# A change to a kernel

A Trainium2 kernel in raw Bass. Each change is traced through the code before it is run; then its result is given, and at the end why.

## The inputs

From the reference program:

~~~python
kernel_name = 'mk_vit_tower_d4_tok_img768_r4_ed808c'
~~~

The reference program's inputs, by name, type and shape:

~~~text
x: float32 [32, 3, 96, 96]
L0_tok_g1: float32 [36, 768]
L0_tok_W: float32 [192, 768]
L0_tok_b: float32 [192]
L0_tok_g2: float32 [36, 192]
L0_attn_w_qkv: float32 [192, 2304]
L0_attn_scale: float32 [12]
L0_attn_w_out: float32 [768, 192]
L0_attn_b_out: float32 [192]
L0_ffn_w_fc_sh: float32 [192, 192]
L0_ffn_w_proj_sh: float32 [192, 192]
L0_ffn_w1: float32 [8, 192, 192]
L0_ffn_w2: float32 [8, 192, 192]
L0_ffn_router_w: float32 [8, 192]
L0_ffn_balance_bias: float32 [8]
L1_attn_w_qkv: float32 [192, 576]
L1_attn_w_proj: float32 [192, 192]
L1_attn_b_proj: float32 [192]
L1_ffn_in_weight: float32 [768, 192]
L1_ffn_in_bias: float32 [768]
L1_ffn_out_weight: float32 [768, 192]
L2_attn_W_attn: float32 [192, 576]
L2_attn_b_attn: float32 [576]
L2_attn_W_proj: float32 [192, 192]
L2_attn_b_proj: float32 [192]
L2_ffn_gumbel_weights: float32 [3]
L2_ffn_n1l_g: float32 [192]
L2_ffn_n1l_b: float32 [192]
L2_ffn_n1s_g: float32 [192]
L2_ffn_n1s_b: float32 [192]
L2_ffn_w_qkv: float32 [192, 576]
L2_ffn_w_proj: float32 [192, 192]
L2_ffn_b_proj: float32 [192]
L2_ffn_n2l_g: float32 [192]
L2_ffn_n2l_b: float32 [192]
L2_ffn_n2s_g: float32 [192]
L2_ffn_n2s_b: float32 [192]
L2_ffn_w_fc1: float32 [192, 768]
L2_ffn_b_fc1: float32 [768]
L2_ffn_w_fc2: float32 [768, 192]
L2_ffn_b_fc2: float32 [192]
L3_attn_in_proj_w: float32 [16, 768, 192]
L3_attn_conv_w: float32 [16, 384, 1, 4]
L3_attn_conv_b: float32 [16, 384]
L3_attn_x_proj_w: float32 [16, 80, 384]
L3_attn_dt_proj_w: float32 [16, 384, 48]
L3_attn_dt_proj_b: float32 [16, 384]
L3_attn_A_log: float32 [16, 384, 16]
L3_attn_D: float32 [16, 384]
L3_attn_out_proj_w: float32 [16, 192, 384]
L3_attn_norm_w: float32 [16, 192]
L3_attn_final_norm_w: float32 [192]
L3_ffn_enc_w: float32 [192, 64]
L3_ffn_enc_b: float32 [64]
L3_ffn_sw_w: float32 [64, 8]
L3_ffn_sw_b: float32 [8]
L3_ffn_w1: float32 [8, 192, 64]
L3_ffn_b1: float32 [8, 64]
L3_ffn_w2: float32 [8, 64, 192]
L3_ffn_b2: float32 [8, 192]
~~~

## The kernel

This version passes the check below. Parts that the changes do not touch are left out, as marked.

~~~python
from contextlib import ExitStack
import numpy as np
import concourse.bass as bass
from concourse import mybir
F32 = mybir.dt.float32
BF16 = mybir.dt.bfloat16
ALU = mybir.AluOpType
ACT = mybir.ActivationFunctionType
AX = mybir.AxisListType
B = 32
N = 36
C = 192
T = B * N
# ... lines 14 to 19 left out
CH = 384
NCH = T // CH
HALF = T // 2
Q4 = T // 4
# ... lines 24 to 28 left out
LAYERS = 16
DI = 384
JC = DI // 128
ST = 16
DR = 48
# ... lines 34 to 36 left out
        self.sem = nc.alloc_semaphore(name)
        self.base = 0
        self.total = 0
    def at(self, n):
        return n + self.base
# ... lines 42 to 51 left out
def after_first(n):
    return not isinstance(n, int) or n > 0
def bc(ap, shape):
    return ap.broadcast_to(shape)
def build(nc, a, out):
    ctx = ExitStack()
    sig = {}
    def S(name):
        if name not in sig:
            sig[name] = Signal(nc, name)
        return sig[name]
    def sb(stack, name, shape, dt=F32):
        return stack.enter_context(nc.sbuf_tensor(name, shape, dt))
    with ctx:
# ... lines 66 to 68 left out
        ident = sb(ctx, "ident", [128, 128])
# ... lines 70 to 72 left out
        ps = ctx.enter_context(nc.psum_tensor("ps", [128, 8, 512], F32))
        def loaded(group):
            return S("loaded_" + group)
        NB = T // 128
        def layer_norm(src, dst, name, affine=None, loads=(), also_dve=None, also_pool=None):
            with ExitStack() as st:
# ... lines 79 to 82 left out
                mean_ready, centered, squared = S("ln_mean"), S("ln_centered"), S("ln_squared")
                var_ready, std_ready, rstd_ready = S("ln_var"), S("ln_std"), S("ln_rstd")
                rstd_spread, normed = S("ln_rstd_spread"), S("ln_normed")
                with nc.Block() as block:
# ... lines 87 to 96 left out
                    def _(pe):
# ... lines 98 to 110 left out
                        for c in range(NCH):
                            for i in range(NB // NCH):
                                block_of = c * NB // NCH + i
                                last = pe.matmul(ps[:CP, 4 + c, i * 128:(i + 1) * 128],
                                                 bc(rstd[:, block_of:block_of + 1], [128, CP]), ident[:, :],
# ... lines 116 to 118 left out
                    def _(dve):
                        for c in range(NCH):
                            cs = slice(c * CH, (c + 1) * CH)
                            dve.wait_ge(mean_ready.sem, mean_ready.at(c + 1))
                            dve.tensor_tensor(d[:, :, cs], src[:, :, cs], bc(ps[:CP, c:c + 1, :CH], [CP, KC, CH]),
# ... lines 124 to 126 left out
                        for c in range(NCH):
                            cs = slice(c * CH, (c + 1) * CH)
                            dve.wait_ge(rstd_spread.sem, rstd_spread.at(c + 1))
                            dve.tensor_tensor(dst[:, :, cs], d[:, :, cs], bc(ps[:CP, 4 + c:5 + c, :CH], [CP, KC, CH]),
# ... lines 131 to 153 left out
        def attention(name, group, x, wq, wk, wv, mask, out_t, heads16=True, rope=None, select=None):
# ... lines 155 to 166 left out
            with ExitStack() as st:
# ... lines 168 to 185 left out
                x_copied, qk_made, qk_copied = S("at_x_copied"), S("at_qk_made"), S("at_qk_copied")
                se_made, se_copied, scored, maxed = S("at_se_made"), S("at_se_copied"), S("at_scored"), S("at_maxed")
                exped, p_turned, p_copied = S("at_exped"), S("at_p_turned"), S("at_p_copied")
                v_made, v_copied, o_made, recip = S("at_v_made"), S("at_v_copied"), S("at_o_made"), S("at_recip")
                o_scaled, o_turned, o_copied = S("at_o_scaled"), S("at_o_turned"), S("at_o_copied")
                rotated, dropped, moved, capped, scale_set = (
                    S("at_rotated"), S("at_dropped"), S("at_moved"), S("at_capped"), S("at_scale"))
# ... lines 193 to 198 left out
                with nc.Block() as block:
# ... lines 200 to 209 left out
                    def _(pe):
# ... lines 211 to 260 left out
                        def back(t, fronts):
                            pe.wait_ge(exped.sem, exped.at(t + 1))
                            pe.wait_ge(qk_copied.sem, qk_copied.at(fronts))
                            for g in range(3):
                                if g == 2:
                                    pe.wait_ge(p_copied.sem, p_copied.at(3 * t + 1))
                                for i in range(4):
                                    e = 4 * g + i
                                    last = pe.transpose(ps[:TW, 4 + g % 2, i * TW:(i + 1) * TW],
                                                        p[:, e // 3, e % 3, :], ident[:TW, :TW])
# ... lines 271 to 282 left out
                            for i in range(OC):
                                b, col = i // 3, (i % 3) * TW
                                last = pe.transpose(ps[:OP, 6 + b, col:col + TW], o[:, i * OP:(i + 1) * OP],
                                                    ident[:TW, :TW])
# ... lines 287 to 331 left out
                    def _(dve):
                        def front(t):
# ... lines 334 to 362 left out
                            if select is not None:
                                def shift(b0):
                                    dve.tensor_tensor(shifted[:, b0:b0 + 2, :, :],
                                                      bc(se[:, :].unsqueeze(1).unsqueeze(1), [TW, 2, 3, TW]),
# ... lines 367 to 404 left out
                        def back(t):
# ... lines 406 to 412 left out
                            for b in range(nb):
                                hb = H // nb
                                last = dve.tensor_tensor(
                                    o[:, b * hb * D:(b + 1) * hb * D].rearrange("p (h d) -> p h d", d=D),
                                    ps[:TW, 6 + b, :hb * D].rearrange("p (h d) -> p h d", d=D),
                                    bc(rtot[:, b * hb:(b + 1) * hb].unsqueeze(2), [TW, hb, D]), ALU.mult)
# ... lines 419 to 454 left out
        def project(group, src, weight, bias, dst, res, width=CH):
            projected = S("projected")
# ... lines 457 to 479 left out
        with ExitStack() as st:
            masks_f = sb(st, "masks_f", [TW, 4, 3 * TW])
            identity_made = S("identity_made")
            with nc.Block() as block:
# ... lines 484 to 487 left out
                def _(pool):
                    pool.memset(ident[:, :], 0.0).then_inc(identity_made.sem, 1)
# ... lines 490 to 496 left out
                    pool.affine_select(out=ident[:, :], in_=ident[:, :], compare_op=ALU.not_equal, fill=1.0,
                                       base=0, pattern=[[-1, 128]], channel_multiplier=1).then_inc(identity_made.sem, 1)
                @block.scalar
                def _(act):
                    act.wait_ge(identity_made.sem, identity_made.at(2))
                    act.activation(ident_bf[:, :], ident[:TW, :TW], ACT.Copy)
                    act.wait_ge(loaded("const").sem, loaded("const").total)
                    act.activation(masks[:, :, :], masks_f[:, :, :], ACT.Copy)
        def patch_embedding():
            with ExitStack() as st:
# ... lines 507 to 520 left out
                squared, gained, summed, ms_made, root, inv = (S("tok_squared"), S("tok_gained"), S("tok_summed"),
                                                              S("tok_ms"), S("tok_root"), S("tok_inv"))
                embedded, y_done, y_squared, y_gained = S("tok_embedded"), S("tok_y"), S("tok_y_squared"), S("tok_y_gained")
                with nc.Block() as block:
# ... lines 525 to 545 left out
                    def _(pool):
                        pool.wait_ge(loaded("tok").sem, loaded("tok").total)
                        for k in range(6):
                            pool.wait_ge(squared.sem, squared.at(k + 1))
                            v = pT[:, k, :].rearrange("p (b n) -> p b n", n=N)
                            pool.tensor_tensor(v, v, bc(g1[:, k:k + 1, :], [128, B, N]), ALU.mult).then_inc(gained.sem, 1)
# ... lines 552 to 571 left out
                    def _(dve):
# ... lines 573 to 583 left out
                        dve.tensor_copy(rfull.rearrange("p (b n) -> p b n", n=N),
                                        bc(r1[:, :].unsqueeze(2), [CP, B, N])).then_inc(inv.sem, 1)
# ... lines 586 to 598 left out
                        for m in range(KC):
                            v = y[:, m, :].rearrange("p (b n) -> p b n", n=N)
                            last = dve.tensor_tensor(v, v, bc(g2[:, m:m + 1, :], [CP, B, N]), ALU.mult)
# ... lines 602 to 606 left out
                        for m in range(KC):
                            dve.tensor_tensor(h[:, m, :T].rearrange("p (b n) -> p b n", n=N),
                                              y[:, m, :].rearrange("p (b n) -> p b n", n=N),
                                              bc(r2[:, :].unsqueeze(2), [CP, B, N]), ALU.mult)
# ... lines 611 to 625 left out
        def store_output():
            with nc.Block() as block:
                @block.sync
                def _(sp):
                    stored = S("stored")
                    sp.dma_start(out, h[:, :, :T]).then_inc(stored.sem, 16)
                    sp.wait_ge(stored.sem, 16)
        def route(name, group, top_n, logits, balance, comb_t):
            tiles = T // 128
            pad = 8 - top_n
            with ExitStack() as st:
# ... lines 637 to 643 left out
                made, scored, stepped, combined, turned = (S("route_logits"), S("route_scored"), S("route_stepped"),
                                                           S("route_combined"), S("route_turned"))
                with nc.Block() as block:
                    @block.tensor
                    def _(pe):
# ... lines 649 to 651 left out
                        for i in range(tiles):
                            last = pe.transpose(ps[:8, 1 + i // 3, i % 3 * 128:(i % 3 + 1) * 128], comb[:, i, :],
                                                ident[:, :])
# ... lines 655 to 665 left out
                    def _(dve):
                        dve.memset(choice[:, :, :], 3 * NEG).then_inc(stepped.sem, 1)
                        dve.wait_ge(stepped.sem, stepped.next())
                        values = choice[:, :, :8]
                        if top_n == 2:
                            dve.wait_ge(loaded(group).sem, loaded(group).total)
                            dve.wait_ge(scored.sem, scored.at(1))
                            dve.tensor_tensor(values, sc[:, :, :],
                                                   bc(balance.unsqueeze(1), [128, tiles, 8]), ALU.add).then_inc(stepped.sem, 1)
                            dve.wait_ge(stepped.sem, stepped.next())
                        else:
                            dve.wait_ge(made.sem, made.at(1))
                            dve.tensor_copy(values, ps[:, 0, :tiles * 8].rearrange("p (t e) -> p t e", e=8)).then_inc(stepped.sem, 1)
                            dve.wait_ge(stepped.sem, stepped.next())
                        for i in range(tiles):
                            last = dve.max(top[:, i, :], choice[:, i, :8])
                        last.then_inc(stepped.sem, 1)
                        dve.wait_ge(stepped.sem, stepped.next())
                        if top_n == 1:
                            dve.tensor_tensor(sc[:, :, :], values, bc(top[:, :, 0:1], [128, tiles, 8]),
                                              ALU.subtract).then_inc(scored.sem, 1)
                        dve.memset(top[:, :, top_n:], 3 * NEG).then_inc(stepped.sem, 1)
                        dve.wait_ge(stepped.sem, stepped.next())
                        for i in range(tiles):
                            last = dve.match_replace(marked[:, i, :], top[:, i, :], choice[:, i, :], 2 * NEG)
                        last.then_inc(stepped.sem, 1)
                        dve.wait_ge(stepped.sem, stepped.next())
                        dve.tensor_scalar(comb[:, :, :], marked[:, :, :8], NEG, None, ALU.is_lt).then_inc(stepped.sem, 1)
                        dve.wait_ge(stepped.sem, stepped.next())
                        if top_n == 2:
                            dve.tensor_tensor(comb[:, :, :], comb[:, :, :], sc[:, :, :], ALU.mult).then_inc(stepped.sem, 1)
                            dve.wait_ge(stepped.sem, stepped.next())
                            dve.tensor_reduce(tot[:, :], comb[:, :, :], AX.X, ALU.add).then_inc(stepped.sem, 1)
                            dve.wait_ge(stepped.sem, stepped.next())
                            dve.tensor_scalar(tot[:, :], tot[:, :], 1e-20, None, ALU.add).then_inc(stepped.sem, 1)
                            dve.wait_ge(stepped.sem, stepped.next())
                        else:
                            dve.wait_ge(scored.sem, scored.at(2))
                            dve.tensor_reduce(tot[:, :], sc[:, :, :], AX.X, ALU.add).then_inc(stepped.sem, 1)
                            dve.wait_ge(stepped.sem, stepped.next())
                        dve.reciprocal(rtot[:, :], tot[:, :]).then_inc(stepped.sem, 1)
                        dve.wait_ge(stepped.sem, stepped.next())
                        dve.tensor_tensor(comb[:, :, :], comb[:, :, :], bc(rtot[:, :].unsqueeze(2), [128, tiles, 8]),
# ... lines 709 to 714 left out
                stepped.restart()
        def l0_ffn():
            with ExitStack() as st:
# ... lines 718 to 725 left out
                hid = sb(st, "moe_hid", [CP, 2, KC, CH])
                def beside(dve):
                    dve.tensor_copy(pick[:, :, :], bc(ident[:E8, :E8].unsqueeze(2), [E8, E8, CP]))
# ... lines 729 to 739 left out
                hidden, relued, shared_out, weighted, summed, added = (
                    S("moe_hidden"), S("moe_relued"), S("moe_rc_made"), S("moe_weighted"), S("moe_summed"), S("moe_added"))
                with nc.Block() as block:
                    @block.tensor
                    def _(pe):
# ... lines 745 to 757 left out
                        def second(c, e):
                            n = c * NE + e
                            pe.wait_ge(weighted.sem, weighted.at(n + 1))
                            if e == 0:
                                if after_first(c):
                                    pe.wait_ge(added.sem, added.at(c))
                            for m in range(KC):
                                for k in range(KC):
                                    last = pe.matmul(ps[:CP, 4 + m, :CH], w2[:, e, k, m * CP:(m + 1) * CP],
                                                     hid[:, e % 2, k, :], start=e == 0 and k == 0,
# ... lines 768 to 790 left out
                    def _(dve):
                        def chunk(c):
                            for e in range(NE):
# ... lines 794 to 798 left out
                                if e < E8:
                                    if after_first(n):
                                        dve.wait_ge(weighted.sem, weighted.at(n))
                                    dve.tensor_tensor(rc[:, :, :], rr, bc(ps[:CP, 6 + e % 2:7 + e % 2, :CH], [CP, KC, CH]),
                                                      ALU.mult).then_inc(shared_out.sem, 1)
                                    dve.wait_ge(shared_out.sem, shared_out.at(c * E8 + e + 1))
                                    dve.tensor_tensor(hid[:, e % 2, :, :], rc[:, :, :], rr, ALU.mult).then_inc(weighted.sem, 1)
                                else:
                                    dve.tensor_tensor(hid[:, e % 2, :, :], rr, rr, ALU.mult).then_inc(weighted.sem, 1)
                            dve.wait_ge(summed.sem, summed.at((c + 1) * NE))
                            hc = h[:, :, bass.ds(c * CH, CH)]
                            dve.tensor_tensor(hc, hc, ps[:CP, 4:6, :CH], ALU.add).then_inc(added.sem, 1)
# ... lines 811 to 816 left out
                added.raised(NCH)
        def gelu_mlp(group, x, chunks, width, variants, bias1, bias2, res, dst, hs):
            hidden, gelued, summed, added, partly = (S("mlp_hidden"), S("mlp_gelued"), S("mlp_summed"), S("mlp_added"),
                                                     S("mlp_partly"))
# ... lines 821 to 824 left out
            with nc.Block() as block:
                @block.tensor
                def _(pe):
                    pe.wait_ge(loaded(group).sem, loaded(group).total)
                    def chunk(c):
# ... lines 830 to 841 left out
                        if after_first(c):
                            pe.wait_ge(added.sem, added.at(c))
# ... lines 844 to 867 left out
                def _(dve):
                    def chunk(c):
# ... lines 870 to 878 left out
                        last.then_inc(added.sem, 1)
# ... lines 880 to 885 left out
            added.raised(count)
# ... lines 887 to 934 left out
        def l2_ffn():
            keep = [C // 1, C // 2, C // 3]
            with ExitStack() as st:
# ... lines 938 to 954 left out
                started, blended = S("blend_started"), S("blend_stepped")
# ... lines 956 to 980 left out
                with ExitStack() as st2:
                    o_t = sb(st2, "o3_t", [CP, KC, TP])
                    attention("at3", "block2", n1, wq, wk, wv, masks[:, 3, :], o_t)
                    project("block2", o_t, lambda c: wo if c < 2 else wos, lambda c: bo if c < 2 else bos, x2, xn, width=Q4)
                layer_norm(x2, n1, "ln7", affine=(gb[:, 2, :, :], gb[:, 3, :, :]))
                with ExitStack() as st2:
                    hs = sb(st2, "f2_hs", [128, 18, Q4])
                    gelu_mlp("block2", n1, (0, 2), Q4, [(w1, C, w2, C)], b1, b2, [h, x2], h, hs)
                    gelu_mlp("block2", n1, (HALF, 2), Q4,
                             [(w1, keep[0], w2s[0], keep[0]), (w1, keep[2], w2s[2], keep[2]),
                              (w1, keep[1], w2s[1], keep[1])], b1, b2s, [h, x2], h, hs)
        def l3_ffn():
            R = 64
            with ExitStack() as st:
# ... lines 995 to 1006 left out
                hid = sb(st, "f3_hid", [128, 4, CH])
                encoded = S("encoded")
                def beside(dve):
                    dve.tensor_copy(pick[:, :, :], bc(ident[:E8, :E8].unsqueeze(2), [E8, E8, R]))
# ... lines 1011 to 1035 left out
                hidden, gelued, weighted, summed, added = (S("f3_hidden"), S("f3_gelued"), S("f3_weighted"),
                                                           S("f3_summed"), S("f3_added"))
                picks = pick[:, :, :].rearrange("p (c e) r -> p c (e r)", e=2)
                with nc.Block() as block:
                    @block.tensor
                    def _(pe):
                        def chunk(c):
# ... lines 1043 to 1052 left out
                            if after_first(c):
                                pe.wait_ge(added.sem, added.at(c))
                            for mo in range(KC):
                                for m in range(4):
                                    pe.matmul(ps[:CP, 4 + mo, :CH], w2[:, m, mo * CP:(mo + 1) * CP], hid[:, m, :],
# ... lines 1058 to 1069 left out
                                if m == 0:
                                    if after_first(4 * c):
                                        act.wait_ge(weighted.sem, weighted.at(4 * c))
                                act.activation(g[:, m, :], ps[:, m % 2, :CH], ACT.Gelu,
                                               bias=b1[:, m:m + 1]).then_inc(gelued.sem, 1)
                        chunk(0)
                        for c in range(1, NCH):
                            chunk(c)
                    @block.vector
                    def _(dve):
                        def chunk(c):
                            if after_first(c):
                                dve.wait_ge(summed.sem, summed.at(c))
                            for m in range(4):
                                dve.wait_ge(gelued.sem, gelued.at(4 * c + m + 1))
                                dve.tensor_tensor(hid[:, m, :], g[:, m, :], ps[:, 2 + m % 2, :CH],
                                                  ALU.mult).then_inc(weighted.sem, 1)
                            dve.wait_ge(summed.sem, summed.at(c + 1))
                            hc = h[:, :, bass.ds(c * CH, CH)]
                            dve.tensor_tensor(hc, hc, ps[:CP, 4:6, :CH], ALU.add).then_inc(added.sem, 1)
                        chunk(0)
                        for c in range(1, NCH):
                            chunk(c)
        def l3_mamba():
            SP = 2 * ST
# ... lines 1095 to 1102 stand in the diff
            DECAY, YB, WB = 0, 4, 6
            QUARTERS = 4 * LAYERS
            x = xn
            layer_norm(h, xn, "ln8")
            with ExitStack() as st:
                w_in = sb(st, "m_w_in", [CP, KC, DI])
                w_gate = sb(st, "m_w_gate", [CP, KC, DI])
                w_norm = sb(st, "m_w_norm", [CP, LAYERS, KC])
                w_mid = sb(st, "m_w_mid", [128, JC, PR + 1])
                w_conv = sb(st, "m_w_conv", [128, JC, 5])
                w_dt = sb(st, "m_w_dt", [DR, DI])
                w_next = sb(st, "m_w_next", [128, JC, ST + 1 + C])
                w_now = sb(st, "m_w_now", [128, JC, C])
                diag_d = sb(st, "m_diag_d", [128, JC, 128])
                a_neg = sb(st, "m_a_neg", [128, JC, ST])
                hn = sb(st, "m_hn", [CP, 2, KC, Q4])
                sq = hn
                cv = sb(st, "m_cv", [128, JC, Q4])
                u = sb(st, "m_u_t", [128, 2, JC, Q4])
                dt = sb(st, "m_dt", [128, 2, JC, Q4])
                dtu = sb(st, "m_dtu", [128, 2, JC, Q4])
                zs = sb(st, "m_zs", [128, 2, JC, Q4])
                proj = sb(st, "m_proj", [PR, 2, Q4])
                bcs = sb(st, "m_bcs", [128, 2, 2 * ST, Q4])
                hid = sb(st, "m_hid", [128, ST, JC, Q4])
                bc_rows = nc.dram_tensor("bc_rows", [2, SP, Q4], F32, kind="Internal").ap()
                w_in_got, w_gate_got, w_mid_got, w_conv_got, w_norm_got = (
                    S("m_w_in_got"), S("m_w_gate_got"), S("m_w_mid_got"), S("m_w_conv_got"), S("m_w_norm_got"))
                w_scan, w_set, a_set, d_set = S("m_w_scan"), S("m_w_set"), S("m_a_set"), S("m_d_set")
                cleared = S("m_cleared")
                squared, ms, rstd, normed = S("m_squared"), S("m_ms"), S("m_rstd"), S("m_normed")
                u_made, conv0, conv, u_ready = S("m_u_made"), S("m_conv0"), S("m_conv"), S("m_u_ready")
# ... lines 1135 to 1141 stand in the diff
                def cols(q):
                    return slice(q * Q4, (q + 1) * Q4)
                def images(ap):
                    return ap.rearrange("p (b t) -> p b t", t=N)
                def wide(bank):
                    return ps[:, bank:bank + 2, :].rearrange("p b c -> p (b c)")[:, :JQ]
                def pieces(bank):
                    flat = wide(bank)
                    for j, lo, hi, first in ((0, 0, Q4, True), (1, Q4, 512, False), (1, 512, 2 * Q4, True),
                                             (2, 2 * Q4, JQ, False)):
                        yield j, flat[:, lo:hi], slice(lo - j * Q4, hi - j * Q4), first
                def started(Q):
                    return not (isinstance(Q, int) and Q < 0)
                class Norm:
                    @staticmethod
                    def square(act, R, q):
                        if after_first(R - 3):
                            act.wait_ge(added.sem, added.at(R - 3))
                        if after_first(R - 1):
                            act.wait_ge(z_made.sem, z_made.at(R - 1))
                        act.activation(sq[:, q % 2, :, :], x[:, :, cols(q)], ACT.Square).then_inc(squared.sem, 1)
                    @staticmethod
                    def mean(pe, R, q):
                        pe.wait_ge(squared.sem, squared.at(R + 1))
                        if isinstance(R, int) and R == 1:
                            pe.wait_ge(stepped.sem, stepped.at(1))
                        if after_first(R - 1):
                            pe.wait_ge(z_ready.sem, z_ready.at(R - 1))
                        if after_first(R - 2):
                            pe.wait_ge(added.sem, added.at(R - 2))
                        for k in range(KC):
                            last = pe.matmul(ps[:CP, WB, :Q4], ones_mean[:CP, :CP], sq[:, q % 2, k, :], start=k == 0, stop=k == KC - 1)
                        last.then_inc(ms.sem, 1)
                    @staticmethod
                    def log(act, R, q):
                        act.wait_ge(ms.sem, ms.at(R + 1))
                        act.activation(hn[:, q % 2, 0, :], ps[:CP, WB, :Q4], ACT.Ln, bias=eps[:CP, 0:1]).then_inc(rstd.sem, 1)
                    @staticmethod
                    def exp(act, R, q):
                        act.wait_ge(rstd.sem, rstd.at(2 * R + 1))
                        act.activation(ps[:CP, WB, :Q4], hn[:, q % 2, 0, :], ACT.Exp, scale=-0.5).then_inc(rstd.sem, 1)
                    @staticmethod
                    def scale(dve, R, q, l):
                        dve.wait_ge(rstd.sem, rstd.at(2 * R + 2))
                        for k in range(KC):
                            w = w_norm[:, l, k:k + 1] if isinstance(l, int) else w_norm[:, bass.ds(l, 1), k]
                            last = dve.scalar_tensor_tensor(hn[:, q % 2, k, :], x[:, k, cols(q)], w, ps[:CP, WB, :Q4],
                                                            ALU.mult, ALU.mult)
                        last.then_inc(normed.sem, 1)
                class Prepare:
                    @staticmethod
                    def in_proj(pe, w, q, made):
                        for j, o, t, first in pieces(WB):
# ... lines 1195 to 1199 left out
                    def u_proj(pe, R, q, l):
                        pe.wait_ge(w_in_got.sem, w_in_got.at(16 * (l + 1)))
                        pe.wait_ge(normed.sem, normed.at(R + 1))
                        if after_first(R):
                            pe.wait_ge(stepped.sem, stepped.at(R))
                        Prepare.in_proj(pe, w_in, q, u_made)
                    @staticmethod
                    def z_proj(pe, Q, q, l):
                        pe.wait_ge(w_gate_got.sem, w_gate_got.at(16 * (l + 1)))
                        pe.wait_ge(driven_dve.sem, driven_dve.at(NDD * Q + 2))
                        Prepare.in_proj(pe, w_gate, q, z_made)
                    @staticmethod
                    def tap0(act, R, l):
                        act.wait_ge(w_conv_got.sem, w_conv_got.at(16 * (l + 1)))
                        act.wait_ge(u_made.sem, u_made.at(R + 1))
                        for j in range(JC):
                            last = act.activation(cv[:, j, :], wide(WB)[:, j * Q4:(j + 1) * Q4], ACT.Identity,
# ... lines 1217 to 1219 left out
                    def tap(dve, R, s):
                        if s == 1:
                            dve.wait_ge(conv0.sem, conv0.at(R + 1))
                        else:
                            dve.wait_ge(conv.sem, conv.at(3 * R + s - 1))
                        for j in range(JC):
                            o = images(cv[:, j, :])[:, :, s:]
                            last = dve.scalar_tensor_tensor(o, images(wide(WB)[:, j * Q4:(j + 1) * Q4])[:, :, :N - s],
                                                            w_conv[:, j, 3 - s:4 - s], o, ALU.mult, ALU.add)
                        last.then_inc(conv.sem, 1)
                    @staticmethod
                    def silu_u(act, P, q):
                        act.wait_ge(conv.sem, conv.at(3 * P + 3))
                        if after_first(P - 1):
                            act.wait_ge(dtu_made.sem, dtu_made.at(P - 1))
                            act.wait_ge(y_summed.sem, y_summed.at(ST * (P - 2) + 1))
                        act.activation(u[:, q % 2, :, :], cv[:, :, :], ACT.Silu).then_inc(u_ready.sem, 1)
                    @staticmethod
                    def silu_z(act, Q, q):
                        act.wait_ge(z_made.sem, z_made.at(Q + 1))
                        if after_first(Q - 1):
                            act.wait_ge(gated.sem, gated.at(Q - 1))
                        act.activation(zs[:, q % 2, :, :], wide(WB).rearrange("p (j t) -> p j t", j=JC),
                                       ACT.Silu).then_inc(z_ready.sem, 1)
                    @staticmethod
                    def mid_proj(pe, P, q, l):
                        pe.wait_ge(u_ready.sem, u_ready.at(P + 1))
# ... lines 1247 to 1252 stand in the diff
                        last.then_inc(proj_made.sem, 1)
                    @staticmethod
                    def copy_proj(act, P, q):
                        act.wait_ge(proj_made.sem, proj_made.at(P + 1))
                        if after_first(P - 1):
                            act.wait_ge(dt_made.sem, dt_made.at(P - 1))
                            act.wait_ge(bc_out.sem, bc_out.at(16 * (P - 1)))
                            act.wait_ge(driven_dve.sem, driven_dve.at(NDD * (P - 1)))
                        act.activation(proj[:, q % 2, :], ps[:PR, WB, :Q4], ACT.Copy).then_inc(proj_copied.sem, 1)
                    @staticmethod
                    def dt_proj(pe, P, q):
                        pe.wait_ge(proj_copied.sem, proj_copied.at(P + 1))
                        if after_first(P):
                            pe.wait_ge(driven_dve.sem, driven_dve.at(NDD * (P - 1) + DRIVE_DVE.index(8) + 1))
                        for j, o, t, first in pieces(WB):
                            last = pe.matmul(o, w_dt[:, j * 128:(j + 1) * 128], proj[:DR, q % 2, t], start=first, stop=True,
                                             skip_group_check=True)
                        last.then_inc(dt_made.sem, 1)
                    @staticmethod
                    def softplus(act, P, q):
                        act.wait_ge(dt_made.sem, dt_made.at(P + 1))
                        if after_first(P - 1):
                            act.wait_ge(out_made.sem, out_made.at(P - 1))
                        for j in range(JC):
                            last = act.activation(dt[:, q % 2, j, :], wide(WB)[:, j * Q4:(j + 1) * Q4], ACT.Softplus,
                                                  bias=w_mid[:, j, PR:PR + 1])
                        last.then_inc(stepped.sem, 1)
                    @staticmethod
                    def dt_u(dve, P, q):
                        dve.wait_ge(stepped.sem, stepped.at(P + 1))
                        if after_first(P - 1):
                            dve.wait_ge(driven_pool.sem, driven_pool.at(NDP * (P - 1)))
                        dve.tensor_tensor(dtu[:, q % 2, :, :], dt[:, q % 2, :, :], u[:, q % 2, :, :],
                                          ALU.mult).then_inc(dtu_made.sem, 1)
                    @staticmethod
                    def spread_rows(sp, P, q):
                        sp.wait_ge(proj_copied.sem, proj_copied.at(P + 1))
                        if P >= 2:
                            sp.wait_ge(b_spread.sem, b_spread.at(16 * (P - 1)))
                            sp.wait_ge(c_spread.sem, c_spread.at(16 * (P - 1)))
                        sp.dma_start(bc_rows[q % 2], proj[DR:, q % 2, :]).then_inc(bc_out.sem, 16)
                        sp.wait_ge(bc_out.sem, bc_out.at(16 * (P + 1)))
                        if P >= 2:
                            sp.wait_ge(driven_pool.sem, driven_pool.at(NDP * (P - 1)))
                            sp.wait_ge(driven_dve.sem, driven_dve.at(NDD * (P - 1)))
                        sp.dma_start(bcs[:, q % 2, 0:ST, :], bc(bc_rows[q % 2, 0:ST, :].unsqueeze(0), [128, ST, Q4])
                                     ).then_inc(b_spread.sem, 16)
                        if P >= 2:
                            sp.wait_ge(read_out.sem, read_out.at(ST * (P - 1)))
                        sp.dma_start(bcs[:, q % 2, ST:SP, :], bc(bc_rows[q % 2, ST:SP, :].unsqueeze(0), [128, ST, Q4])
                                     ).then_inc(c_spread.sem, 16)
                def set_a(act, l, Q):
                    act.wait_ge(w_scan.sem, w_scan.at(16 * (l + 1)))
                    if after_first(Q):
                        act.wait_ge(decayed.sem, decayed.at(ST * Q))
                    act.activation(a_neg[:, :, :], w_next[:, :, :ST], ACT.Exp).then_inc(a_set.sem, 1)
                    act.wait_ge(a_set.sem, a_set.at(2 * l + 1))
                    act.activation(a_neg[:, :, :], a_neg[:, :, :], ACT.Copy, scale=-1.0).then_inc(a_set.sem, 1)
                def set_d(act, l, Q):
                    if after_first(Q):
                        act.wait_ge(y_summed.sem, y_summed.at(ST * (Q - 1) + 1))
                    for j in range(JC):
                        last = act.activation(diag_d[:, j, :], ident[:, :], ACT.Identity, scale=w_next[:, j, ST:ST + 1])
                    last.then_inc(d_set.sem, 1)
                def set_w(act, l, Q):
                    if after_first(Q):
                        act.wait_ge(out_made.sem, out_made.at(Q))
                    act.activation(w_now[:, :, :], w_next[:, :, ST + 1:], ACT.Copy).then_inc(w_set.sem, 1)
                def decays(act, Q, q, n, l):
                    if n == 0:
                        act.wait_ge(stepped.sem, stepped.at(Q + 1))
                        act.wait_ge(a_set.sem, a_set.at(2 * l + 2))
                    if after_first(ST * Q + n - 1):
                        act.wait_ge(scanned.sem, scanned.at(ST * Q + n - 1))
                    for j in range(JC):
                        d = images(wide(DECAY + 2 * (n % 2))[:, j * Q4:(j + 1) * Q4])
# ... lines 1329 to 1369 stand in the diff
                    pool.wait_ge(b_spread.sem, b_spread.at(16 * (Q + 1)))
                    if after_first(ST * (Q - 1) + n + 1):
                        pool.wait_ge(y_summed.sem, y_summed.at(ST * (Q - 1) + n + 1))
                    pool.tensor_tensor(hid[:, n, :, :], dtu[:, q % 2, :, :], bc(bcs[:, q % 2, n:n + 1, :], [128, JC, Q4]),
                                       ALU.mult).then_inc(driven_pool.sem, 1)
                def scan(dve, Q, q, n):
                    dve.wait_ge(decayed.sem, decayed.at(ST * Q + n + 1))
                    if n in DRIVE_DVE:
                        dve.wait_ge(driven_dve.sem, driven_dve.at(NDD * Q + DRIVE_DVE.index(n) + 1))
                    else:
                        dve.wait_ge(driven_pool.sem, driven_pool.at(NDP * Q + DRIVE_POOL.index(n) + 1))
                    v = hid[:, n, :, :].rearrange("p j t -> p (j t)")
                    dve.tensor_tensor_scan(v, wide(DECAY + 2 * (n % 2)), v, 0.0, ALU.mult, ALU.add).then_inc(scanned.sem, 1)
                def read(pool, Q, q, n):
                    pool.wait_ge(scanned.sem, scanned.at(ST * Q + n + 1))
                    if n == 0:
                        pool.wait_ge(c_spread.sem, c_spread.at(16 * (Q + 1)))
                    pool.tensor_tensor(hid[:, n, :, :], hid[:, n, :, :], bc(bcs[:, q % 2, ST + n:ST + n + 1, :], [128, JC, Q4]),
                                       ALU.mult).then_inc(read_out.sem, 1)
                def yz(q):
                    return dt[:, q % 2, :, :]
                def skip_y(pe, Q, q, l):
                    pe.wait_ge(u_ready.sem, u_ready.at(Q + 1))
                    pe.wait_ge(d_set.sem, d_set.at(l + 1))
                    if after_first(Q):
# ... lines 1395 to 1397 left out
                def sum_y(pe, Q, q, n):
                    pe.wait_ge(read_out.sem, read_out.at(ST * Q + n + 1))
                    v = hid[:, n, :, :].rearrange("p j t -> p (j t)")
                    for lo, hi in ((0, 512), (512, JQ)):
                        last = pe.matmul(wide(YB)[:, lo:hi], ident[:, :], v[:, lo:hi], start=False, stop=n == ST - 1,
                                         skip_group_check=True)
                    last.then_inc(y_summed.sem, 1)
                def gate(dve, Q, q):
                    dve.wait_ge(y_summed.sem, y_summed.at(ST * (Q + 1)))
                    dve.wait_ge(z_ready.sem, z_ready.at(Q + 1))
                    dve.wait_ge(decayed.sem, decayed.at(ST * (Q + 1)))
                    dve.tensor_tensor(yz(q), zs[:, q % 2, :, :], wide(YB).rearrange("p (j t) -> p j t", j=JC),
                                      ALU.mult).then_inc(gated.sem, 1)
                def out_proj(pe, Q, q, l, last_one):
                    pe.wait_ge(gated.sem, gated.at(Q + 1))
                    pe.wait_ge(w_set.sem, w_set.at(l + 1))
                    if last_one:
                        pe.wait_ge(driven_dve.sem, driven_dve.at(NDD * QUARTERS))
                    else:
                        pe.wait_ge(z_ready.sem, z_ready.at(Q + 2))
                    for m in range(KC):
                        for j in range(JC):
                            last = pe.matmul(ps[:CP, WB + m, :Q4], w_now[:, j, m * CP:(m + 1) * CP], yz(q)[:, j, :],
                                             start=j == 0, stop=j == JC - 1)
                    last.then_inc(out_made.sem, 1)
                def add_out(dve, Q, q):
                    dve.wait_ge(out_made.sem, out_made.at(Q + 1))
                    dve.tensor_tensor(x[:, :, cols(q)], x[:, :, cols(q)], ps[:CP, WB:WB + 2, :Q4], ALU.add).then_inc(added.sem, 1)
                with nc.Block() as block:
                    @block.sync
                    def _(sp):
# ... lines 1429 to 1436 left out
                        def mid_weights(l):
                            if l:
                                sp.wait_ge(stepped.sem, stepped.at(4 * l))
                            sp.dma_start(w_mid[:, :, :], a["m_w_mid"][l][:, :, :PR + 1]).then_inc(w_mid_got.sem, 16)
                            sp.dma_start(w_dt[:, :], a["m_w_dt"][l]).then_inc(w_mid_got.sem, 16)
                        def conv_weights(l):
                            if l:
                                sp.wait_ge(conv.sem, conv.at(12 * l))
                            sp.dma_start(w_conv[:, :, :], a["m_w_mid"][l][:, :, PR + 1:]).then_inc(w_conv_got.sem, 16)
# ... lines 1446 to 1475 left out
                    def _(pool):
                        def layer(l, last):
                            for q in range(4):
                                Q, P, p = 4 * l + q, 4 * l + q + 1, (q + 1) % 4
                                more = not (last and q == 3)
                                for n in range(ST):
# ... lines 1482 to 1487 left out
                                        drive_pool(pool, Q, q, m)
                                    if m >= ST and more:
                                        drive_pool(pool, P, p, m - ST)
                        drive_pool(pool, 0, 0, 2)
                        drive_pool(pool, 0, 0, 3)
                        layer(0, False)
                        for l in range(1, LAYERS - 1):
                            layer(l, False)
                        layer(LAYERS - 1, True)
                        read(pool, QUARTERS - 1, 3, ST - 1)
                    @block.tensor
                    def _(pe):
                        def layer(l, last):
                            for q in range(4):
                                Q, P, p = 4 * l + q, 4 * l + q + 1, (q + 1) % 4
                                before = started(Q - 1)
                                more = not (last and q == 3)
                                norm = not (last and q >= 2)
                                Prepare.z_proj(pe, Q, q, l)
                                if before:
                                    sum_y(pe, Q - 1, (q - 1) % 4, 14)
                                    sum_y(pe, Q - 1, (q - 1) % 4, 15)
                                if before:
                                    out_proj(pe, Q - 1, (q - 1) % 4, l if q else l - 1, False)
                                skip_y(pe, Q, q, l)
# ... lines 1513 to 1523 stand in the diff
                                sum_y(pe, Q, q, 4)
                                if more:
                                    Prepare.dt_proj(pe, P, p)
                                sum_y(pe, Q, q, 5)
                                sum_y(pe, Q, q, 6)
                                if norm:
# ... lines 1530 to 1545 stand in the diff
                        Prepare.u_proj(pe, 0, 0, 0)
                        Prepare.mid_proj(pe, 0, 0, 0)
# ... lines 1548 to 1555 stand in the diff
                        layer(LAYERS - 1, True)
                        for n in range(14, ST):
                            sum_y(pe, QUARTERS - 1, 3, n)
                        out_proj(pe, QUARTERS - 1, 3, LAYERS - 1, True)
                    @block.scalar
                    def _(act):
                        def layer(l, last):
                            for q in range(4):
                                Q, P, p = 4 * l + q, 4 * l + q + 1, (q + 1) % 4
                                more = not (last and q == 3)
                                norm = not (last and q >= 2)
                                if q == 0:
                                    set_a(act, l, Q)
                                decays(act, Q, q, 0, l)
                                decays(act, Q, q, 1, l)
                                if q == 0:
                                    set_d(act, l, Q)
                                decays(act, Q, q, 2, l)
                                if more:
                                    Prepare.silu_u(act, P, p)
                                Prepare.silu_z(act, Q, q)
                                decays(act, Q, q, 3, l)
                                if norm:
                                    Norm.square(act, Q + 2, (q + 2) % 4)
                                decays(act, Q, q, 4, l)
                                decays(act, Q, q, 5, l)
# ... lines 1582 to 1588 left out
                                if more:
                                    Prepare.copy_proj(act, P, p)
                                decays(act, Q, q, 8, l)
                                if more:
# ... lines 1593 to 1614 left out
                    def _(dve):
                        def layer(l, last):
                            for q in range(4):
                                Q, P, p = 4 * l + q, 4 * l + q + 1, (q + 1) % 4
                                before = started(Q - 1)
                                more = not (last and q == 3)
                                norm = not (last and q >= 2)
                                for n in range(ST):
# ... lines 1623 to 1637 left out
                                    if n == 8 and more:
# ... lines 1639 to 1643 left out
                                    if n == 15 and more:
# ... lines 1645 to 1660 left out
                        gate(dve, QUARTERS - 1, 3)
                        add_out(dve, QUARTERS - 1, 3)
            with ExitStack() as st:
# ... lines 1664 to 1666 left out
                fsq, fms, fstd, finv = S("fin_squared"), S("fin_ms"), S("fin_std_made"), S("fin_steps")
# ... lines 1668 to 1727 left out
def layouts(i):
# ... lines 1729 to 1791 left out
    proj = i["L3_attn_x_proj_w"].transpose(0, 2, 1)
    d |= {
        "m_w_in": np.stack([chunked(i["L3_attn_in_proj_w"][l].T, CP) for l in range(LAYERS)]),
        "m_w_norm": np.stack([chunked(i["L3_attn_norm_w"][l], CP) for l in range(LAYERS)], 1),
        "m_w_mid": np.stack([chunked(np.concatenate(
            [proj[l], i["L3_attn_dt_proj_b"][l][:, None], i["L3_attn_conv_w"][l][:, 0],
# ... lines 1798 to 1818 left out
~~~

## The check

Each version is built for the chip and then run in the instruction-level simulator with its race detector on. The run must end, and the outputs must be finite and agree with the reference within bounds. A version can fail by a data race, a semaphore race, a deadlock, NaN or inf, wrong values, a read of memory that it has not written, or a refusal by the build. The simulator fills memory that was never written with NaN and refuses most reads of bytes that still belong to an earlier tile.

## Change 1, to the kernel above

~~~diff
--- before.py
+++ after.py
@@ -1095,8 +1095,6 @@
             PR = DR + SP
             JQ = JC * Q4
             DRIVE_DVE = (0, 1, 4, 6, 7, 8, 13, 14, 15)
-            ROW_BANK = {0: 1, 1: 0, 6: 1, 7: 1, 8: 1, 13: 0, 14: 1, 15: 0}
-            ROWS = tuple(ROW_BANK)
             DRIVE_POOL = (2, 3, 5, 9, 10, 11, 12)
             POOL_STEP = {1: 5, 3: 9, 5: 10, 7: 11, 9: 12, 12: 2 + ST, 14: 3 + ST}
             NDD, NDP = len(DRIVE_DVE), len(DRIVE_POOL)
@@ -1135,7 +1133,7 @@
                 z_made, z_ready = S("m_z_made"), S("m_z_ready")
                 proj_made, proj_copied, dt_made, stepped, dtu_made = (S("m_proj_made"), S("m_proj_copied"), S("m_dt_made"),
                                                                       S("m_stepped"), S("m_dtu_made"))
-                bc_out, b_spread, c_spread, b_row = S("m_bc_out"), S("m_b_spread"), S("m_c_spread"), S("m_b_row")
+                bc_out, b_spread, c_spread = S("m_bc_out"), S("m_b_spread"), S("m_c_spread")
                 decayed, driven_dve, driven_pool, scanned, read_out, y_summed = (
                     S("m_decayed"), S("m_driven_dve"), S("m_driven_pool"), S("m_scanned"), S("m_read_out"), S("m_y_summed"))
                 gated, out_made, added = S("m_gated"), S("m_out_made"), S("m_added")
@@ -1247,6 +1245,8 @@
                         pe.wait_ge(w_mid_got.sem, w_mid_got.at(32 * (l + 1)))
                         if after_first(P):
                             pe.wait_ge(normed.sem, normed.at(min(P + 2, QUARTERS) if isinstance(P, int) else P + 2))
+                        if after_first(P - 1):
+                            pe.wait_ge(added.sem, added.at(P - 1))
                         for j in range(JC):
                             last = pe.matmul(ps[:PR, WB, :Q4], w_mid[:, j, 0:PR], u[:, q % 2, j, :],
                                              start=j == 0, stop=j == JC - 1)
@@ -1329,41 +1329,12 @@
                         last = act.activation(d[:, :, 1:], images(dt[:, q % 2, j, :])[:, :, 1:], ACT.Exp,
                                               scale=a_neg[:, j, n:n + 1])
                     last.then_inc(decayed.sem, 1)
-                def spread_row(pe, Q, q, n):
-                    pe.wait_ge(proj_copied.sem, proj_copied.at(Q + 1))
-                    if n == 6:
-                        pe.wait_ge(z_ready.sem, z_ready.at(Q + 1))
-                        if after_first(Q):
-                            pe.wait_ge(added.sem, added.at(Q))
-                    if n in (7, 8):
-                        pe.wait_ge(driven_dve.sem, driven_dve.at(NDD * Q + DRIVE_DVE.index(n)))
-                    if n == 13:
-                        pe.wait_ge(conv.sem, conv.at(3 * (min(Q + 3, QUARTERS) if isinstance(Q, int) else Q + 3)))
-                        pe.wait_ge(stepped.sem, stepped.at(min(Q + 2, QUARTERS) if isinstance(Q, int) else Q + 2))
-                        pe.wait_ge(driven_dve.sem, driven_dve.at(NDD * Q + DRIVE_DVE.index(8) + 1))
-                    if n == 15:
-                        pe.wait_ge(driven_dve.sem, driven_dve.at(NDD * Q + DRIVE_DVE.index(13) + 1))
-                    if n == 0:
-                        if after_first(Q):
-                            pe.wait_ge(driven_dve.sem, driven_dve.at(NDD * (Q - 1) + DRIVE_DVE.index(14) + 1))
-                        else:
-                            pe.wait_ge(conv.sem, conv.at(6))
-                    if n == 1 and after_first(Q):
-                        pe.wait_ge(driven_dve.sem, driven_dve.at(NDD * Q))
-                    row = DR + n
-                    pe.matmul(ps[:, WB + ROW_BANK[n], :Q4], bc(ident[:PR, row:row + 1], [PR, 128]), proj[:, q % 2, :],
-                              start=True, stop=True).then_inc(b_row.sem, 1)
                 def drive_dve(dve, Q, q, n):
                     dve.wait_ge(dtu_made.sem, dtu_made.at(Q + 1))
                     if after_first(ST * (Q - 1) + n + 1):
                         dve.wait_ge(y_summed.sem, y_summed.at(ST * (Q - 1) + n + 1))
-                    if n in ROWS:
-                        dve.wait_ge(b_row.sem, b_row.at(len(ROWS) * Q + ROWS.index(n) + 1))
-                        row = ps[:, WB + ROW_BANK[n]:WB + ROW_BANK[n] + 1, :Q4]
-                    else:
-                        dve.wait_ge(b_spread.sem, b_spread.at(16 * (Q + 1)))
-                        row = bcs[:, q % 2, n:n + 1, :]
-                    dve.tensor_tensor(hid[:, n, :, :], dtu[:, q % 2, :, :], bc(row, [128, JC, Q4]),
+                    dve.wait_ge(b_spread.sem, b_spread.at(16 * (Q + 1)))
+                    dve.tensor_tensor(hid[:, n, :, :], dtu[:, q % 2, :, :], bc(bcs[:, q % 2, n:n + 1, :], [128, JC, Q4]),
                                       ALU.mult).then_inc(driven_dve.sem, 1)
                 def drive_pool(pool, Q, q, n):
                     pool.wait_ge(dtu_made.sem, dtu_made.at(Q + 1))
@@ -1513,11 +1484,8 @@
                                 sum_y(pe, Q, q, 0)
                                 if norm:
                                     Norm.mean(pe, Q + 2, (q + 2) % 4)
-                                spread_row(pe, Q, q, 6)
                                 sum_y(pe, Q, q, 1)
-                                spread_row(pe, Q, q, 7)
                                 sum_y(pe, Q, q, 2)
-                                spread_row(pe, Q, q, 8)
                                 sum_y(pe, Q, q, 3)
                                 if more:
                                     Prepare.mid_proj(pe, P, p, l if q < 3 else l + 1)
@@ -1530,16 +1498,9 @@
                                     Prepare.u_proj(pe, Q + 2, (q + 2) % 4, l + 1 if q >= 2 else l)
                                 for n in range(7, 10):
                                     sum_y(pe, Q, q, n)
-                                spread_row(pe, Q, q, 13)
-                                spread_row(pe, Q, q, 14)
                                 sum_y(pe, Q, q, 10)
-                                spread_row(pe, Q, q, 15)
                                 sum_y(pe, Q, q, 11)
-                                if more:
-                                    spread_row(pe, P, p, 0)
                                 sum_y(pe, Q, q, 12)
-                                if more:
-                                    spread_row(pe, P, p, 1)
                                 sum_y(pe, Q, q, 13)
                         pe.wait_ge(cleared.sem, cleared.at(1))
                         Norm.mean(pe, 0, 0)
@@ -1548,8 +1509,6 @@
                         Prepare.dt_proj(pe, 0, 0)
                         Norm.mean(pe, 1, 1)
                         Prepare.u_proj(pe, 1, 1, 0)
-                        spread_row(pe, 0, 0, 0)
-                        spread_row(pe, 0, 0, 1)
                         layer(0, False)
                         for l in range(1, LAYERS - 1):
                             layer(l, False)
~~~

### Trace

1. Hunks in order.
 - Constants: `ROW_BANK` and `ROWS` go; `DRIVE_DVE` (9 entries) and `DRIVE_POOL` (7) stay.
 - Signals: `b_row` goes.
 - `mid_proj`: gains `added.at(P - 1)` when `after_first(P - 1)`; it writes PSUM bank WB = 6.
 - `spread_row` goes, with its matmuls into banks 6 and 7 and its waits on `proj_copied`, `z_ready`, `added`, `driven_dve`, `conv` and `stepped`.
 - `drive_dve`: always waits `b_spread.at(16 * (Q + 1))` and reads `bcs[:, q % 2, n:n + 1, :]`.
 - PE layer loop and prologue: all `spread_row` calls go.

2. Operand. `bcs` is [128, 2, 32, 288] F32. The slice [128, 1, 288] broadcast to [128, 3, 288] is the form `drive_pool` reads. Both SBUF inputs start at partition 0. The row holds `proj[DR + n]`, written by ACT, sent to `bc_rows` and broadcast by DMA; the old identity matmul selected the same row. Rows 0:ST carry every n in 0..15, so `DRIVE_DVE` values index written rows.

3. Can `bcs` be read before it lands? For Q=0 the wait is 16, for Q=5 it is 96. Two DMAs in flight on one semaphore could fill the count early. DMA P issues only after `proj_copied.at(P + 1)`. On ACT, `copy_proj(P)` follows `decays(Q, 5)` with P = Q+1, which waits `scanned.at(ST * Q + 4)`. That needs scan 3, which needs `drive_pool(Q, 3)`, which waits `b_spread` for Q. DMA P-1 has therefore landed before DMA P starts, and the count is exact.

4. Can a later DMA overwrite `bcs` under a DVE read? Slot q%2 is reused two quarters later. `spread_rows` waits `driven_dve.at(NDD * (P - 1))`: for P=2 that is 9, all the drives of quarter 0, rows 0, 1, 6, 7, 8, 13, 14 and 15 included. The count covers the new reads because every drive increments it.

5. Does the extra `b_spread` wait close a cycle? Drives 0 and 1 of P formerly needed no DMA. The DMA for P needs `proj_copied(P + 1)`, drives up to quarter P-2, and older spreads; none is drive (P, 0). The SP queue also carries weight loads whose placement is left out. `POOL_STEP[12] = 2 + ST` makes the pool issue `drive_pool(P, 2)` at step 12 of Q, waiting on that same `b_spread`. Reads trail by one step, as the closing `read(pool, QUARTERS - 1, 3, ST - 1)` shows, so read 13 comes after it, and `sum_y(Q, 13)` precedes `z_proj(P)` on PE. The old version therefore already needed the DMA for P before `z_proj(P)`, so an SP load waiting on that projection could not stand ahead of it. For Q=0 the SP start is unseen.

6. Banks 6 and 7 without the removed waits, in PE order for quarter Q: `z_proj(Q)`, `out_proj(Q-1)`, `mean(Q+2)`, `mid_proj(Q+1)`, `dt_proj(Q+1)`, `u_proj(Q+2)`. Each handover is taken in turn.

7. `u_proj(Q+1)` to `z_proj(Q)`. The old n = 13 wait on `conv` is gone. Can `z_proj` overwrite while the taps still read? It waits `driven_dve.at(NDD * Q + 2)`. The DVE lines are partly left out but untouched. In the old kernel drive 13 of the previous quarter waited on a row that waited on those taps, so on the in-order DVE queue the taps had to stand before drive 13, hence before drives 0 and 1 of Q. For Q=0 the old row 0 waited `conv.at(6)`, giving the same order. The Trainium skill's VectorE page says the next op, if it is held, does not start until the pipe empties, but that this is no data-visibility fence. Here it is a completed read against a later write, and the increment comes from the later drive. `tap0` on ACT is ordered through `conv0`. The hazard is closed.

8. `z_proj(Q)` to `out_proj(Q-1)`: the printed `z_ready.at(Q + 2)`, called with Q-1, means the silu of Q has finished. `out_proj` to `mean(Q+2)`: `added.at(R - 2)` is `added.at(Q)`, so `add_out(Q-1)` is done. For Q=0 there is no `out_proj`, and `mean` waits `z_ready.at(1)`.

9. `mean` to `mid_proj`: `normed.at(P + 2)` is Q+3, after `scale` has read bank 6. `mid_proj` to `dt_proj`: `proj_copied`. `dt_proj` to `u_proj`: `stepped.at(Q + 2)`, the softplus of Q+1. The prologue holds as well: `mean(1)` waits `stepped.at(1)`.

10. Quarters with no `mean`. At Q=62, P=63, `normed.at(64)` says nothing of `add_out(61)`, which reads both banks; the old row 6 waited `added.at(62)`. The new line gives exactly `added.at(62)`. That also implies `z_ready(63)`, since `out_proj(61)` waited on it. Could it hang? The old PE waited the same value earlier in its stream, so no new dependence arises. For P=0 and 1 the wait is skipped, with no `out_proj` outstanding.

11. Q=63. `z_proj(63)` follows the softplus of 63: drive (63, 0) needs `dtu_made(64)`, which needs `stepped(64)`. The final `out_proj(63)` must follow `silu_z(63)` and `add_out(62)`. It waits `gated.at(64)`; the gate waits `z_ready.at(64)`. The gate stands on DVE after the layer loop, hence after `add_out(62)`, which the old kernel forced before drive 6.

12. `proj` reuse: the removed matmul reads leave only `dt_proj` and the SP read, covered by `dt_made.at(P - 1)` and `bc_out.at(16 * (P - 1))`. `hid` still has its `y_summed` wait. No printed line names `b_row`, `ROWS` or `spread_row` any longer.

13. Weighing: the riskiest place is `z_proj` overwriting banks 6 and 7 with no direct `conv` wait, closed by `driven_dve.at(NDD * Q + 2)` and DVE order. The no-`mean` gap at quarter 62 is closed by the added `added.at(P - 1)`. Left open are unseen SP, Pool and DVE lines. The forecast is a pass.

Verdict before the run: it passes the check (chance of passing: 90 in 100).

### Result

The version passed the check. It also gave the right result on a Trainium2 chip.

## Why change 1 passed

A near version failed with a data race:

~~~text
PsumBankConflict: PSUM bank conflict (core 0): PE WRITE(ps) and the earlier DVE READ(ps) both use PSUM bank 6, partitions 0-31, and nothing orders them: the earlier instruction is DVE instruction #3500 and engine PE is only synchronized with DVE instructions through #3499.
Prior Instruction I-32493 : DVE TensorTensor wait:S[m_out_made]>=62 out=[dt.float32@xn_set+288:[[2376, 96], [1188, 2], [1, 288]]] in=[dt.float32@xn_set+288:[[2376, 96], [1188, 2], [1, 288]], dt.float32@ps_set+3072:[[4096, 96], [512, 2], [1, 288]]] op=AluOpType.add  update:S[m_added]++1
[cut]
~~~

From that version to this one:

~~~diff
--- before.py
+++ after.py
@@ -1246,4 +1246,6 @@
                         if after_first(P):
                             pe.wait_ge(normed.sem, normed.at(min(P + 2, QUARTERS) if isinstance(P, int) else P + 2))
+                        if after_first(P - 1):
+                            pe.wait_ge(added.sem, added.at(P - 1))
                         for j in range(JC):
                             last = pe.matmul(ps[:PR, WB, :Q4], w_mid[:, j, 0:PR], u[:, q % 2, j, :],
~~~

The change is most easily broken at `mid_proj` for P = 63, issued in quarter Q = 62. It writes PSUM bank 6 (`WB = 6`), and `add_out` for quarter 61 reads banks 6 and 7. In most quarters `Norm.mean` stands ahead of `mid_proj` and waits `added.at(R - 2)`. In the last layer `norm = not (last and q >= 2)` is false at Q = 62, so no mean is issued there. The remaining wait `normed.at(min(P + 2, QUARTERS) ...)` gives 64, and the scale that raises it to 64 belongs to quarter 61's lookahead and says nothing of `add_out(61)`. The passing kernel before the change was protected by `spread_row(62, 6)`, which waited `added.at(62)`; change 1 removed it. The added `pe.wait_ge(added.sem, added.at(P - 1))` gives 62 again.

The near version differs only by that wait and its `if` guard. Its message names the DVE add that waits `S[m_out_made]>=62` and increments `m_added`: `add_out(61)`. PE is synchronized only through #3499, one short of #3500. The PE write is not named in full; the first PE write to bank 6 after `out_proj(61)` in the printed code is `mid_proj(63)`, and the two added lines stand directly before it. The ordering rule comes from the message, and the Trainium skill's PSUM page treats such overlap as a hardware collision.

The trace in hindsight. Step 10 decided it: it found that `normed.at(64)` does not cover `add_out(61)` at Q = 62 and that the new line yields `added.at(62)`, which is the pair in the near version's message. Recounted, P + 2 = 65 is capped to 64 and P - 1 = 62. Steps 5 and 7 rest partly on left-out SP, Pool and DVE lines and infer order from the old kernel's waits; step 11's gate order does too. The pass settles those doubts for the simulator, and the stated chip run gave the right result.

To carry over. When removing instructions that carry semaphore waits, check for each later write to the same PSUM bank whether another wait still covers the last reader, above all in the final trips where a conditional step that usually carries that wait is skipped.
